# A change to a kernel

A Trainium2 kernel in raw Bass. Each change is traced through the code before it is run; then its result is given, and at the end why.

## The inputs

From the reference program:

~~~python
kernel_name = 'mk_macaron_d1_jaxref_r8_a5b7fc'
~~~

The reference program's inputs, by name, type and shape:

~~~text
L0_attn_x: float32 [1, 1024, 256]
L0_attn_Wq: float32 [256, 256]
L0_attn_Wk: float32 [256, 256]
L0_attn_Wv: float32 [256, 256]
L0_attn_Wo: float32 [256, 256]
L0_attn_norm_w: float32 [256]
L0_ffn_gate_w: float32 [16, 256]
L0_ffn_sgate_w: float32 [1, 256]
L0_ffn_w13: float32 [16, 352, 256]
L0_ffn_w2: float32 [16, 256, 176]
L0_ffn_shared_gate_up_w: float32 [1408, 256]
L0_ffn_shared_down_w: float32 [256, 704]
~~~

## The kernel

This version passes the check below. Parts that the changes do not touch are left out, as marked.

~~~python
from contextlib import ExitStack
import numpy as np
import concourse.bass as bass
from concourse import mybir
F32 = mybir.dt.float32
I32 = mybir.dt.int32
ALU = mybir.AluOpType
ACT = mybir.ActivationFunctionType
AX = mybir.AxisListType
P = 128
N = 1024
D = 256
KD = D // P
NT = N // P
HALF = 512
NE, TOPK = 16, 4
FE, FS = 176, 704
KE = FE // 2
NC = NE + 1
CH = 64
NH = 2
LN_EPS, RMS_EPS = 1e-5, 1e-6
# ... lines 23 to 29 stand in the diff
UNITS = 2 * NJ
C_ID, C_TRI, C_LE, C_SE, C_ST, C_SLOT, C_TILE = 0, 128, 384, 512, 640, 768, 768 + TL
C_ALL = C_TILE + TL
I_TOK, I_DUMP = 0, NT
I_ALL = NT + TL
def spread(a, axis, n):
    a = a.unsqueeze(axis)
    shape = list(a.shape)
    shape[axis] = n
    return a.broadcast_to(shape)
def macaron(nc, x, w13, w2, wsh1, wsh2, wgate, wkqv, woT, normw, consts, iconsts, out):
    ctx = ExitStack()
    def sb(name, shape, dt=F32):
        return ctx.enter_context(nc.sbuf_tensor(name, shape, dt))
    def sem(name):
        return ctx.enter_context(nc.semaphore(name))
    with ctx:
        ps = ctx.enter_context(nc.psum_tensor("ps", [P, 8, HALF], F32))
        slots_dram = nc.dram_tensor("slots", [SLOTS, ROW], F32, kind="Internal").ap()
        sums_dram = [[nc.dram_tensor(f"sums{f}_{a}", [N + P, D], F32, kind="Internal").ap() for a in range(NA)]
# ... lines 50 to 52 left out
        X = sb("X", [P, NT, D])
        XR = sb("XR", [P, NT, ROW])
        XT = sb("XT", [P, KD, N])
# ... lines 56 to 59 left out
        WG = sb("WG", [P, KD, NC])
        WA = sb("WA", [P, KD, 3 * D])
        WO = sb("WO", [P, NH, D])
        nw = sb("nw", [P, NH])
        eps_ln = sb("eps_ln", [P, 1])
        eps_rms = sb("eps_rms", [P, 1])
        one = sb("one", [P, 1])
        ones = sb("ones", [P, P])
        zeros = sb("zeros", [P, ROW])
        warm = sb("warm", [P, HALF], mybir.dt.bfloat16)
        st6 = sb("st6", [P, NT, 6])
        mv = sb("mv", [P, NT, 2])
        lnv = sb("lnv", [P, NT])
        rstd = sb("rstd", [P, NT])
# ... lines 74 to 102 left out
        xt = [area(2048 + h * D, D) for h in range(2)]
        sg = [area(2560 + h * FE, FE) for h in range(2)]
        hm = [area(2560 + (2 + h) * FE, FE) for h in range(2)]
        ht = [ar[0:KE, 3264 + h * D:3264 + (h + 1) * D] for h in range(2)]
        xs_all = sb("xs", [P, NX * ROW])
# ... lines 108 to 115 stand in the diff
        E1 = sb("E1", [P, NH, N])
        V = back
        steps = sb("steps", [P, D])
# ... lines 119 to 126 stand in the diff
        rl = sb("rl", [P, NT])
        rr = sb("rr", [P, NT])
        ident = cst[:, C_ID:C_ID + P]
        tri2 = cst[:, C_TRI:C_TRI + NH * P].bitcast(I32)
# ... lines 131 to 137 left out
        s_x = [sem(f"s_x{q}") for q in range(4)]
        s_cst, s_wg, s_ws, s_we, s_wa, s_fill, s_zero, s_out = (
            sem(n) for n in "s_cst s_wg s_ws s_we s_wa s_fill s_zero s_out".split())
        s_set, s_ids = sem("s_set"), sem("s_ids")
        s_mv, s_ln, s_rs, s_xn, s_tp, s_xc = (sem(n) for n in "s_mv s_ln s_rs s_xn s_tp s_xc".split())
        s_lg, s_lgc, s_ex, s_sgx, s_sel, s_rank, s_pos, s_disp, s_tab, s_chain = (
            sem(n) for n in "s_lg s_lgc s_ex s_sgx s_sel s_rank s_pos s_disp s_tab s_chain".split())
        s_ug, s_uu, s_usi, s_uh, s_u2, s_xsh = (sem(n) for n in "s_ug s_uu s_usi s_uh s_u2 s_xsh".split())
        s_xs = [sem(f"s_xs{i}") for i in range(NX)]
        s_tx, s_xtc, s_l1, s_sil, s_hm, s_ht, s_htc, s_l2, s_y = (
            sem(n) for n in "s_tx s_xtc s_l1 s_sil s_hm s_ht s_htc s_l2 s_y".split())
# ... lines 149 to 156 stand in the diff
        block = ctx.enter_context(nc.Block())
        def wait(eng, s, v):
            if v > 0:
                eng.wait_ge(s, v)
        def half(h):
            return slice(h * HALF, (h + 1) * HALF)
        def tok(t):
            return slice(t * P, (t + 1) * P)
# ... lines 165 to 175 stand in the diff
            return len(range(a, TL, NA))
        @block.sync
        def _(sp):
            for q in range(4):
                sp.dma_start(X[:, 2 * q:2 * q + 2, :], x[:, 2 * q:2 * q + 2, :]).then_inc(s_x[q], 16)
            sp.dma_start(cst[:, :], consts).then_inc(s_cst, 16)
            sp.dma_start(ics[:, :], iconsts).then_inc(s_cst, 16)
            sp.dma_start(WG[:, :, :], wgate).then_inc(s_wg, 16)
            sp.dma_start(WS1[:, :, :, :], wsh1).then_inc(s_ws, 16)
            sp.dma_start(WS2[:, :, :], wsh2).then_inc(s_ws, 16)
            sp.wait_ge(s_set, 1)
            sp.dma_start(slots_dram.rearrange("(t p) n -> p t n", p=P), spread(zeros[:, :], 1, TL)).then_inc(s_fill, 16)
            for e in range(0, NE, 4):
                sp.dma_start(W13[:, e:e + 4, :, :], w13[:, e:e + 4, :, :]).then_inc(s_we, 16)
# ... lines 190 to 196 stand in the diff
            sp.dma_start(nw[:, :], normw).then_inc(s_wa, 16)
            for f in range(2):
                sp.wait_ge(s_disp, 16 * NT * TOPK * (f + 1))
                for i in range(TL):
                    wait(sp, s_hm, TL * f + i - NX + 1)
# ... lines 202 to 211 stand in the diff
            sp.wait_ge(s_out, 16 * NT)
        @block.tensor
        def _(pe):
            def keep_warm(n, bank):
                for _ in range(n):
# ... lines 217 to 223 stand in the diff
            def logits(f, t):
                pe.wait_ge(s_xc, NT * 2 * f + t + 1)
                for k in range(KD):
                    mm = pe.matmul(ps[:, 2, t * NC:(t + 1) * NC], XT[:, k, tok(t)], WG[:, k, :], start=k == 0, stop=k == KD - 1)
                if t == NT - 1:
                    mm.then_inc(s_lg, 1)
            def ranks(f):
                pe.wait_ge(s_sel, f + 1)
                pe.matmul(ps[:, 3, 0:NT * NE], ones[:, :], upto[:, :, :].rearrange("p e t -> p t e"), start=True, stop=False)
                pe.matmul(ps[:, 3, 0:NT * NE], minus_later, gt[:, :, :].rearrange("p t e -> p (t e)"), start=False, stop=True)
                pe.matmul(ps[:, 3, NT * NE:NT * NE + NE], ones[:, :], upto[:, :, NT - 1], start=True, stop=True).then_inc(s_rank, 1)
            def unit_in(f, u):
# ... lines 236 to 238 left out
                wait(pe, s_uh, UNITS * f + u - 1)
                last = j == NJ - 1
                for k in range(KD):
                    mm = pe.matmul(ps[:, 4 + u % 2, :], WS1[:, k, 2 * (NJ - 1) if last else j, :], XT[:, k, half(h)],
                                   start=k == 0, stop=k == KD - 1)
                mm.then_inc(s_ug, 1)
                if not last:
                    for k in range(KD):
                        mm = pe.matmul(ps[:, 6 + u % 2, :], WS1[:, k, NJ - 1 + j, :], XT[:, k, half(h)],
                                       start=k == 0, stop=k == KD - 1)
                    mm.then_inc(s_uu, 1)
            def unit_out(f, u):
# ... lines 251 to 257 left out
                rows = slice(0, LAST if j == NJ - 1 else P)
                for i in range(4):
                    mm = pe.matmul(ps[:, 2 * h + i // 2, i % 2 * D:(i % 2 + 1) * D], Hs[u % 2][rows, tok(i)], WS2[rows, j, :],
                                   start=j == 0 and i % 2 == 0, stop=j == NJ - 1, skip_group_check=True)
                mm.then_inc(s_u2, 1)
            def slot_turn(f, i):
# ... lines 264 to 267 left out
                for k in range(KD):
                    mm = pe.transpose(ps[:, i % 2, k * P:(k + 1) * P], xs[i % NX][:, k * P:(k + 1) * P], ident)
                mm.then_inc(s_tx, 1)
            def slot_in(f, i, e):
# ... lines 272 to 278 left out
                for k in range(KD):
                    w = W13[:, bass.ds(e, 1), k, :].rearrange("p a n -> p (a n)")
                    mm = pe.matmul(ps[:, 4 + i % 2, 0:2 * FE], xt[i % 2][:, k * P:(k + 1) * P], w, start=k == 0, stop=k == KD - 1)
                mm.then_inc(s_l1, 1)
            def slot_hidden(f, i):
                pe.wait_ge(s_hm, TL * f + i + 1)
                wait(pe, s_htc, TL * f + i - 1)
                for c in range(2):
                    mm = pe.transpose(ps[0:KE, 6 + i % 2, c * P:(c + 1) * P], hm[i % 2][:, c * KE:(c + 1) * KE], ident)
                mm.then_inc(s_ht, 1)
            def slot_out(f, i, e):
                if i < 2:
                    pe.wait_ge(s_xsh, NT * (f + 1))
                wait(pe, s_y, TL * f + i - 1)
                pe.wait_ge(s_htc, TL * f + i + 1)
                for c in range(2):
                    w = W2[:, bass.ds(e, 1), c, :].rearrange("p a n -> p (a n)")
                    mm = pe.matmul(ps[:, 2 + i % 2, 0:D], ht[i % 2][:, c * P:(c + 1) * P], w, start=c == 0, stop=c == 1)
                mm.then_inc(s_l2, 1)
            def expert(i):
# ... lines 299 to 312 stand in the diff
                unit_out(f, 0)
                for u in range(2, UNITS):
                    unit_in(f, u)
                    unit_out(f, u - 1)
# ... lines 317 to 332 left out
            def attention():
                pe.wait_ge(s_wa, 48)
                for t in range(NT):
                    turned(1, t)
                def project(h, e, cols, bank, done):
                    for k in range(KD):
                        mm = pe.matmul(ps[:, bank + 2 * h + e, :], WA[:, k, cols + e * P:cols + (e + 1) * P], XT[:, k, half(h)],
                                       start=k == 0, stop=k == KD - 1)
                    mm.then_inc(done, 1)
                for cols, bank, done in ((0, 0, a_kp), (D, 4, a_qp)):
                    for h in range(2):
                        pe.wait_ge(s_xc, NT + (4 * h + 4 if cols == 0 else NT))
                        for e in range(NH):
                            project(h, e, cols, bank, done)
                for t in range(NT):
                    pe.wait_ge(a_sk, t // 2 + 1)
                    for k in range(KD):
                        mm = pe.matmul(ps[:, t // 2, t % 2 * D:(t % 2 + 1) * D], XT[:, k, tok(t)], WA[:, k, 2 * D:3 * D],
                                       start=k == 0, stop=k == KD - 1)
# ... lines 352 to 415 stand in the diff
            attention()
            ffn(1)
# ... lines 418 to 442 stand in the diff
                sgate = ps[:, 2, 0:NT * NC].rearrange("p (t c) -> p t c", c=NC)[:, :, NE]
                act.activation(sgt[:, :], sgate, ACT.Exp, scale=-1.0).then_inc(s_sgx, 1)
            def unit(f, u):
                act.wait_ge(s_ug, UNITS * f + u + 1)
                wait(act, s_uh, UNITS * f + u - 1)
                rows = slice(0, LAST if u % NJ == NJ - 1 else P)
                act.activation(Sg[u % 2][rows, :], ps[rows, 4 + u % 2, :], ACT.Silu).then_inc(s_usi, 1)
            def slots(f):
                def turned(i):
                    act.wait_ge(s_tx, TL * f + i + 1)
                    wait(act, s_l1, TL * f + i - 1)
                    act.activation(xt[i % 2], ps[:, i % 2, 0:D], ACT.Copy).then_inc(s_xtc, 1)
                def silu(i):
                    act.wait_ge(s_l1, TL * f + i + 1)
                    wait(act, s_hm, TL * f + i - 1)
                    act.activation(sg[i % 2], ps[:, 4 + i % 2, 0:FE], ACT.Silu).then_inc(s_sil, 1)
                turned(0)
                for i in range(TL):
                    silu(i)
# ... lines 462 to 468 stand in the diff
                slots(f)
# ... lines 470 to 503 stand in the diff
                    wait(act, f_y, t - 3)
                    out_t = ps[:, t % 2, 0:NH * P].rearrange("p (h n) -> p h n", h=NH)
# ... lines 506 to 539 stand in the diff
            act.preload_act_table_set("natural_log_exp_and_others")
            attention()
            ffn(1)
        @block.gpsimd
        def _(pool):
            def dispatch(f):
# ... lines 546 to 548 left out
                for t in range(NT):
                    for r in range(TOPK):
                        pool.indirect_dma_start(
                            out=slots_dram[:, :], out_offset=bass.IndirectOffsetOnAxis(ap=pos[:, t, r:r + 1], axis=0),
                            in_=XR[:, t, :], in_offset=None).then_inc(s_disp, 16)
            def gather_sums(f):
                pool.wait_ge(s_zero, 32 * NA)
                for i in range(TL):
                    a = i % NA
                    pool.wait_ge(s_y, TL * f + i + 1)
                    wait(pool, s_sum[a], 16 * (turns_of(a) * f + i // NA))
                    pool.indirect_dma_start(
                        out=sums_dram[f][a][:, :], out_offset=bass.IndirectOffsetOnAxis(ap=idx[:, i:i + 1], axis=0),
                        in_=ys[i % NY], in_offset=None, compute_op=ALU.add).then_inc(s_sum[a], 16)
            pool.memset(steps[:, :], 1.0).then_inc(a_steps, 1)
            pool.wait_ge(a_steps, 1)
            pool.memset(steps[:, :].rearrange("p (c n) -> p c n", n=CH)[:, :, 0], 0.0).then_inc(a_steps, 1)
# ... lines 566 to 587 stand in the diff
            dispatch(1)
            gather_sums(1)
        @block.vector
        def _(dve):
            chain = [0]
            def link(ins):
                chain[0] += 1
                ins.then_inc(s_chain, 1)
# ... lines 596 to 625 stand in the diff
                    dve.wait_ge(s_uu, ups(f, u))
                wait(dve, s_u2, UNITS * f + u - 1)
                if u % NJ < NJ - 1:
                    ins = dve.tensor_tensor(Hs[u % 2], ps[:, 6 + u % 2, :], Sg[u % 2], ALU.mult)
                else:
                    ins = dve.tensor_tensor(Hs[u % 2][0:LAST, :], ps[LAST:P, 4 + u % 2, :], Sg[u % 2][0:LAST, :], ALU.mult)
                ins.then_inc(s_uh, 1)
            def shared_sums(f, h):
                dve.wait_ge(s_u2, UNITS * f + NJ * (h + 1))
                for i in range(4):
                    t = 4 * h + i
                    dve.scalar_tensor_tensor(X[:, t, :], ps[:, 2 * h + i // 2, i % 2 * D:(i % 2 + 1) * D], gate[:, t:t + 1],
                                             X[:, t, :], ALU.mult, ALU.add).then_inc(s_xsh, 1)
            def choose(f):
                dve.wait_ge(s_lg, f + 1)
                logit = ps[:, 2, 0:NT * NC].rearrange("p (t c) -> p t c", c=NC)[:, :, 0:NE]
                link(dve.tensor_reduce(t1[:, :], logit, AX.X, ALU.max))
                dve.tensor_tensor(lg[:, :, :], logit, experts(t1[:, :]), ALU.subtract).then_inc(s_lgc, 1)
                dve.wait_ge(s_ex, f + 1)
                link(dve.tensor_reduce(t1[:, :], ex[:, :, :], AX.X, ALU.add))
                link(dve.reciprocal(t2[:, :], t1[:, :]))
                link(dve.tensor_tensor(pr[:, :, :], ex[:, :, :], experts(t2[:, :]), ALU.mult))
# ... lines 648 to 696 left out
            def slots(f):
# ... lines 698 to 700 left out
                def hidden(i, e):
# ... lines 702 to 705 left out
                    wait(dve, s_ht, TL * f + i - 1)
                    dve.scalar_tensor_tensor(hm[i % 2], ps[:, 4 + i % 2, FE:2 * FE], row[:, bass.ds(e + R_CF, 1)], sg[i % 2],
                                             ALU.mult, ALU.mult).then_inc(s_hm, 1)
                def turned(i):
                    dve.wait_ge(s_ht, TL * f + i + 1)
                    wait(dve, s_l2, TL * f + i - 1)
                    dve.tensor_copy(ht[i % 2], ps[0:KE, 6 + i % 2, 0:D]).then_inc(s_htc, 1)
                def result(i):
                    dve.wait_ge(s_l2, TL * f + i + 1)
                    if i >= NY:
                        a = (i - NY) % NA
                        dve.wait_ge(s_sum[a], 16 * (turns_of(a) * f + (i - NY) // NA + 1))
                    dve.tensor_copy(ys[i % NY], ps[:, 2 + i % 2, 0:D]).then_inc(s_y, 1)
                dve.wait_ge(s_tab, f + 1)
                e = expert(0)
                for i in range(TL):
                    hidden(i, e)
                    if i + 1 < TL:
                        e = expert(i + 1)
                    if i > 0:
# ... lines 726 to 740 stand in the diff
                unit(f, 0)
                unit(f, 1)
                tables(f)
                for u in range(2, NJ + 1):
                    unit(f, u)
                shared_sums(f, 0)
                for u in range(NJ + 1, UNITS):
# ... lines 748 to 755 stand in the diff
                    dve.tensor_tensor(Q[:, e, half(h)], ps[:, 4 + i, :], Q[:, e, half(h)], ALU.mult).then_inc(a_q, 1)
                for k in range(NH):
                    ins = dve.tensor_scalar(WO[:, k, :], WO[:, k, :], nw[:, k:k + 1], None, ALU.mult)
# ... lines 759 to 815 stand in the diff
            dve.memset(eps_ln[:, :], LN_EPS)
            dve.memset(eps_rms[:, :], RMS_EPS)
            dve.memset(one[:, :], 1.0).then_inc(s_set, 1)
# ... lines 819 to 832 stand in the diff
        return np.ascontiguousarray(w.reshape(-1, P, w.shape[1]).transpose(1, 0, 2))
    w13, w2 = a["L0_ffn_w13"], a["L0_ffn_w2"]
    sgu, sd = a["L0_ffn_shared_gate_up_w"], a["L0_ffn_shared_down_w"]
    whole = (NJ - 1) * P
    blocks = np.concatenate([sgu[:whole], sgu[FS:FS + whole], sgu[whole:FS], sgu[FS + whole:]])
# ... lines 838 to 844 stand in the diff
    c[:, C_TRI + P:C_TRI + 2 * P] = tri
    c[:, C_LE:C_LE + P] = -(s >= t).astype(np.float32)
    c[:, C_SE:C_SE + P] = t % NE != 0
    c[:, C_ST:C_ST + P] = t % NT != 0
    c[:, C_SLOT:C_SLOT + TL] = np.arange(TL) * P + s
    c[:, C_TILE:C_TILE + TL] = np.arange(TL)
    ic = np.zeros((P, I_ALL), np.int32)
    ic[:, I_TOK:I_TOK + NT] = np.arange(NT) * P + s
    ic[:, I_DUMP:I_DUMP + TL] = N + s
    return {
        "x": tiles(a["L0_attn_x"][0]),
        "w13": np.ascontiguousarray(w13.reshape(NE, 2 * FE, KD, P).transpose(3, 0, 2, 1)),
        "w2": np.ascontiguousarray(w2.reshape(NE, D, 2, KE).transpose(3, 0, 2, 1)),
        "wsh1": np.ascontiguousarray(wsh1),
        "wsh2": np.ascontiguousarray(wsh2),
        "wgate": tiles(np.concatenate([a["L0_ffn_gate_w"], a["L0_ffn_sgate_w"]]).T),
        "wkqv": tiles(np.concatenate([a["L0_attn_Wk"], a["L0_attn_Wq"], a["L0_attn_Wv"]]).T),
        "woT": tiles(a["L0_attn_Wo"].T),
        "normw": np.ascontiguousarray(a["L0_attn_norm_w"].reshape(NH, P).T),
# ... lines 864 to 876 left out
~~~

## The check

Each version is built for the chip and then run in the instruction-level simulator with its race detector on. The run must end, and the outputs must be finite and agree with the reference within bounds. A version can fail by a data race, a semaphore race, a deadlock, NaN or inf, wrong values, a read of memory that it has not written, or a refusal by the build. The simulator fills memory that was never written with NaN and refuses most reads of bytes that still belong to an earlier tile.

## Change 1, to the kernel above

~~~diff
--- before.py
+++ after.py
@@ -23,7 +23,7 @@
 TL = (TOPK * N + NE * (P - 1)) // P
 SLOTS = TL * P
 R_CF, R_ID, ROW = D, D + NE, D + NE + 4
-NA = 3
+NA = 2
 NX, NY = 3, 4
 NJ = 6
 LAST = FS - (NJ - 1) * P
@@ -108,8 +108,7 @@
         xs = [xs_all[:, i * ROW:(i + 1) * ROW] for i in range(NX)]
         ys = [area(3776 + i * D, D) for i in range(NY)]
         back = sb("back", [P, NT, D])
-        acb = [back[:, i * NA:(i + 1) * NA, :] for i in range(2)]
-        tmp = [back[:, 2 * NA + i, :] for i in range(2)]
+        acb = [back[:, i * 2 * NA:(i + 1) * 2 * NA, :].rearrange("p (a t) n -> p a t n", a=NA) for i in range(2)]
         A = area(0, 2 * N).rearrange("p (h n) -> p h n", h=NH)
         K = area(2 * N, 2 * N).rearrange("p (h n) -> p h n", h=NH)
         Q = area(4 * N, 2 * N).rearrange("p (h n) -> p h n", h=NH)
@@ -119,8 +118,12 @@
         Kg = [sb(f"Kg{p}", [P, NH, P]) for p in range(2)]
         Qd = [sb(f"Qd{p}", [P, NH, P]) for p in range(4)]
         Kt = [sb(f"Kt{p}", [P, D]) for p in range(2)]
-        U = [xs_all[:, i * D:(i + 1) * D].rearrange("p (h n) -> p h n", h=NH) for i in range(3)]
-        ST = [sb(f"ST{i}", [P, NH, P]) for i in range(6)]
+        U = [xs_all[:, i * D:(i + 1) * D].rearrange("p (h n) -> p h n", h=NH) for i in range(2)]
+        ST = [sb(f"ST{i}", [P, NH, P]) for i in range(3)]
+        lf = sb("lf", [P, NH, NT])
+        ls = sb("ls", [P, NH, NT])
+        lm = sb("lm", [P, NH, NT])
+        G = sb("G", [P, NH, NT])
         SM = [sb(f"SM{p}", [P, NH * P]) for p in range(3)]
         OT = [sb(f"OT{p}", [P, NH, P]) for p in range(4)]
         Os = [cmp[:, p * 16:(p + 1) * 16, :].rearrange("p t e -> p (t e)").rearrange("p (h n) -> p h n", h=NH) for p in range(2)]
@@ -149,8 +152,8 @@
         s_sum = [sem(f"s_sum{a}") for a in range(NA)]
         s_acb = [sem(f"s_acb{i}") for i in range(2)]
         s_tmp, s_xu = sem("s_tmp"), sem("s_xu")
-        a_kp, a_qp, a_sk, a_sq, a_q, a_wo = (sem("a_" + n) for n in "kp qp sk sq q wo".split())
-        a_steps, a_g, a_L, a_f, a_A, a_e = (sem("a_" + n) for n in "steps g L f A e".split())
+        a_kp, a_qp, a_sk, a_s2, a_sq, a_q, a_wo = (sem("a_" + n) for n in "kp qp sk s2 sq q wo".split())
+        a_steps, a_L, a_K, a_A, a_e = (sem("a_" + n) for n in "steps L K A e".split())
         a_vp, a_v, a_kg, a_qk, a_c, a_kt, a_sc, a_kv, a_sm, a_u, a_st, a_o, a_ow = (
             sem("a_" + n) for n in "vp v kg qk c kt sc kv sm u st o ow".split())
         f_sq, f_y, f_ln, f_r = (sem("f_" + n) for n in "sq y ln r".split())
@@ -165,11 +168,10 @@
         def quarter(q):
             return slice(q * D, (q + 1) * D)
         def t_bank(c, t):
-            return (6 if c == 1 else 0) + t % 2
-        def kv_bank(c):
-            return ps[:, 6 + c, 0:NH * P].rearrange("p (h n) -> p h n", h=NH)
-        def chunk_end(h, g):
-            return E1[:, h, (g + 1) * CH - 1:(g + 1) * CH]
+            return (t % 2, 6 + t % 2, 3)[c]
+        B_KT, B_SC, B_KV, B_Y = 4, 5, 6, 7
+        def rates_to(c, t):
+            return NT // 2 * c + (t // 2 + 1 if c < 2 else t + 1)
         def ups(f, u):
             return (NJ - 1) * (2 * f + u // NJ) + min(u % NJ + 1, NJ - 1)
         def turns_of(a):
@@ -190,7 +192,7 @@
             sp.dma_start(W2[:, :, :, :], w2).then_inc(s_we, 16)
             for f in range(2):
                 for a in range(NA):
-                    sp.dma_start(sums_dram[f][a].rearrange("(t p) n -> p t n", p=P),
+                    sp.dma_start(sums_dram[f][a][:, :].rearrange("(t p) n -> p t n", p=P),
                                  spread(zeros[:, 0:D], 1, NT + 1)).then_inc(s_zero, 16)
             sp.dma_start(WA[:, :, :], wkqv).then_inc(s_wa, 16)
             sp.dma_start(WO[:, :, :], woT).then_inc(s_wa, 16)
@@ -202,10 +204,11 @@
                     sp.dma_start(xs[i % NX], slots_dram[tok(i), :]).then_inc(s_xs[i % NX], 16)
                 for a in range(NA):
                     sp.wait_ge(s_sum[a], 16 * turns_of(a) * (f + 1))
-                for t in range(NT):
-                    wait(sp, s_tmp, NT * f + t - 1)
+                for q in range(NT // 2):
+                    wait(sp, s_xu, NT * 2 * f + 2 * q - 2 if q >= 2 else 0)
                     for a in range(NA):
-                        sp.dma_start(acb[t % 2][:, a, :], sums_dram[f][a][tok(t), :]).then_inc(s_acb[t % 2], 16)
+                        rows = sums_dram[f][a][2 * q * P:(2 * q + 2) * P, :].rearrange("(t p) n -> p t n", p=P)
+                        sp.dma_start(acb[q % 2][:, a, :, :], rows).then_inc(s_acb[q % 2], 16)
             for t in range(NT):
                 sp.wait_ge(s_xu, 2 * NT + t + 1)
                 sp.dma_start(out[tok(t), :], X[:, t, :]).then_inc(s_out, 16)
@@ -217,7 +220,7 @@
                     pe.matmul(ps[:, bank, :], warm[:, 0:P], warm[:, :], start=True, stop=True)
             def turned(c, t):
                 pe.wait_ge(s_xn, NT * c + t + 1)
-                wait(pe, s_xc, NT * c + t - 1)
+                wait(pe, s_xc, NT * c + t - (1 if c < 2 else 0))
                 for k in range(KD):
                     mm = pe.transpose(ps[:, t_bank(c, t), k * P:(k + 1) * P], XR[:, t, k * P:(k + 1) * P], ident)
                 mm.then_inc(s_tp, 1)
@@ -299,14 +302,14 @@
                 return nc.values_load(tab[0:1, i:i + 1], engines=[mybir.EngineType.PE], min_val=0, max_val=NE - 1,
                                       skip_runtime_bounds_check_because="a count of tiles, held at the last expert's number")
             def ffn(f):
-                for t in range(NT + 1):
-                    if t < NT:
-                        if f == 0 and t == 0:
-                            pe.wait_ge(s_cst, 32)
-                            pe.wait_ge(s_wg, 16)
-                        turned(2 * f, t)
-                    if t > 0:
-                        logits(f, t - 1)
+                if f == 0:
+                    pe.wait_ge(s_cst, 32)
+                    pe.wait_ge(s_wg, 16)
+                    for t in range(NT + 1):
+                        if t < NT:
+                            turned(0, t)
+                        if t > 0:
+                            logits(0, t - 1)
                 unit_in(f, 0)
                 unit_in(f, 1)
                 ranks(f)
@@ -352,64 +355,66 @@
                     if t % 2 == 1:
                         mm.then_inc(a_vp, 1)
                 pe.wait_ge(a_q, 4)
-                keep_warm(8, 4)
-                pe.wait_ge(a_v, NT // 2)
-                def turn_k(t, p):
+                keep_warm(8, B_KT)
+                def turn_k(t):
                     pe.wait_ge(a_kg, t + 1)
                     wait(pe, a_kt, t)
                     for h in range(NH):
-                        mm = pe.transpose(ps[:, 3, h * P:(h + 1) * P], Kg[p][:, h, :], ident)
+                        mm = pe.transpose(ps[:, B_KT, h * P:(h + 1) * P], Kg[t % 2][:, h, :], ident)
                     mm.then_inc(a_c, 1)
-                def scores(t, p):
+                def scores(t):
                     pe.wait_ge(a_qk, t + 1)
                     wait(pe, a_sm, t)
                     for h in range(NH):
-                        mm = pe.matmul(ps[:, 2, h * P:(h + 1) * P], Kg[p][:, h, :], Qd[t % 4][:, h, :], start=True, stop=True)
+                        mm = pe.matmul(ps[:, B_SC, h * P:(h + 1) * P], Kg[t % 2][:, h, :], Qd[t % 4][:, h, :], start=True, stop=True)
                     mm.then_inc(a_sc, 1)
-                def kv(t, p):
+                def kv(t):
                     pe.wait_ge(a_kt, t + 1)
-                    wait(pe, a_u, 2 * t)
+                    pe.wait_ge(a_v, t // 2 + 1)
+                    wait(pe, a_u, t)
                     for h in range(NH):
-                        for c in range(2):
-                            r = slice(c * CH, (c + 1) * CH)
-                            mm = pe.matmul(kv_bank(c)[:, h, :], Kt[p][r, h * P:(h + 1) * P], V[r, t, h * P:(h + 1) * P],
-                                           start=True, stop=True)
+                        mm = pe.matmul(ps[:, B_KV, h * P:(h + 1) * P], Kt[t % 2][:, h * P:(h + 1) * P], V[:, t, h * P:(h + 1) * P],
+                                       start=True, stop=True)
                     mm.then_inc(a_kv, 1)
                 def outputs(t):
                     pe.wait_ge(a_sm, t + 1)
                     wait(pe, a_ow, t - 1)
-                    pe.wait_ge(a_st, 2 * t + 1)
+                    pe.wait_ge(a_v, max(t // 2, t % 2) + 1)
+                    wait(pe, a_st, t)
                     for h in range(NH):
                         to = ps[:, t % 2, h * P:(h + 1) * P]
-                        mm = pe.matmul(to, V[:, t, h * P:(h + 1) * P], SM[t % 3][:, h * P:(h + 1) * P],
-                                       start=True, stop=False, skip_group_check=True)
-                        for c in range(2):
-                            g = 2 * t + c
-                            if g > 0:
-                                mm = pe.matmul(to[:, c * CH:(c + 1) * CH], ST[g % 6][:, h, :], Qd[t % 4][:, h, c * CH:(c + 1) * CH],
-                                               start=False, stop=c == 1, skip_group_check=True)
+                        mm = pe.matmul(to, V[:, t, h * P:(h + 1) * P], SM[t % 3][:, h * P:(h + 1) * P], start=True, stop=t == 0)
+                        if t > 0:
+                            mm = pe.matmul(to, ST[t % 3][:, h, :], Qd[t % 4][:, h, :], start=False, stop=True)
                     mm.then_inc(a_o, 1)
                 def product(t):
                     if t == 0:
                         pe.wait_ge(a_wo, 1)
                     pe.wait_ge(a_ow, t + 1)
+                    wait(pe, s_xu, NT + t if t > 0 else 0)
+                    for k in range(NH):
+                        pe.matmul(ps[:, B_Y, 0:D], OT[t % 4][:, k, :], WO[:, k, :], start=k == 0, stop=k == NH - 1)
                     pe.wait_ge(f_sq, t + 1)
-                    wait(pe, s_xu, NT + t - 1)
                     for k in range(NH):
-                        pe.matmul(ps[:, 4 + t % 2, 0:D], OT[t % 4][:, k, :], WO[:, k, :], start=k == 0, stop=k == NH - 1)
-                    for k in range(NH):
-                        mm = pe.matmul(ps[:, 4 + t % 2, D:D + 1], Os[t % 2][:, k, :], ones[:, 0:1], start=k == 0, stop=k == NH - 1)
+                        mm = pe.matmul(ps[:, B_Y, D:D + 1], Os[t % 2][:, k, :], ones[:, 0:1], start=k == 0, stop=k == NH - 1)
                     mm.then_inc(f_y, 1)
-                for t in range(NT + 3):
-                    if t < NT:
-                        turn_k(t, t % 2)
-                        scores(t, t % 2)
-                    if 1 <= t <= NT:
-                        kv(t - 1, (t - 1) % 2)
-                    if 2 <= t < NT + 2:
-                        outputs(t - 2)
-                    if t >= 3:
-                        product(t - 3)
+                for i in range(NT + 6):
+                    if i < NT:
+                        turn_k(i)
+                    if 1 <= i < NT:
+                        kv(i - 1)
+                    if i < NT:
+                        scores(i)
+                    if 1 <= i <= NT:
+                        outputs(i - 1)
+                    if 2 <= i < NT + 2:
+                        product(i - 2)
+                    if i == 5:
+                        pe.wait_ge(a_v, NT // 2)
+                    if 5 <= i < NT + 5:
+                        turned(2, i - 5)
+                    if i >= 6:
+                        logits(1, i - 6)
             pe.wait_ge(s_set, 1)
             keep_warm(6, 3)
             ffn(0)
@@ -418,25 +423,25 @@
         @block.scalar
         def _(act):
             chain = [0]
+            def rates(c, t, n):
+                some = slice(t, t + n)
+                act.wait_ge(s_mv, NT * c + t + n)
+                act.activation(lnv[:, some], mv[:, some, 1], ACT.Ln, bias=eps_ln[:, :]).then_inc(s_ln, 1)
+                act.wait_ge(s_ln, rates_to(c, t))
+                act.activation(rstd[:, some], lnv[:, some], ACT.Exp, scale=-0.5).then_inc(s_rs, 1)
+            def copied(c, t):
+                act.wait_ge(s_tp, NT * c + t + 1)
+                src = ps[:, t_bank(c, t), 0:D].rearrange("p (k n) -> p k n", k=KD)
+                act.activation(XT[:, :, tok(t)], src, ACT.Copy).then_inc(s_xc, 1)
             def norm(c):
-                def rates(q):
-                    two = slice(2 * q, 2 * q + 2)
-                    act.wait_ge(s_mv, NT * c + 2 * q + 2)
-                    act.activation(lnv[:, two], mv[:, two, 1], ACT.Ln, bias=eps_ln[:, :]).then_inc(s_ln, 1)
-                    act.wait_ge(s_ln, NT // 2 * c + q + 1)
-                    act.activation(rstd[:, two], lnv[:, two], ACT.Exp, scale=-0.5).then_inc(s_rs, 1)
-                def copied(t):
-                    act.wait_ge(s_tp, NT * c + t + 1)
-                    src = ps[:, t_bank(c, t), 0:D].rearrange("p (k n) -> p k n", k=KD)
-                    act.activation(XT[:, :, tok(t)], src, ACT.Copy).then_inc(s_xc, 1)
-                rates(0)
-                rates(1)
+                rates(c, 0, 2)
+                rates(c, 2, 2)
                 for q in range(2, 4):
-                    copied(2 * q - 4)
-                    copied(2 * q - 3)
-                    rates(q)
+                    copied(c, 2 * q - 4)
+                    copied(c, 2 * q - 3)
+                    rates(c, 2 * q, 2)
                 for t in range(4, NT):
-                    copied(t)
+                    copied(c, t)
             def router(f):
                 act.wait_ge(s_lgc, f + 1)
                 act.activation(ex[:, :, :], lg[:, :, :], ACT.Exp).then_inc(s_ex, 1)
@@ -462,7 +467,8 @@
                     if i + 1 < TL:
                         turned(i + 1)
             def ffn(f):
-                norm(2 * f)
+                if f == 0:
+                    norm(0)
                 router(f)
                 for u in range(UNITS):
                     unit(f, u)
@@ -470,34 +476,39 @@
             def attention():
                 norm(1)
                 act.preload_act_table(ACT.Sigmoid)
-                for to, bank, done, out_done in ((A, 0, a_kp, a_sk), (Q, 4, a_qp, a_sq)):
-                    for h in range(2):
-                        for e in range(NH):
-                            act.wait_ge(done, 2 * h + e + 1)
-                            act.activation(to[:, e, half(h)], ps[:, bank + 2 * h + e, :], ACT.Sigmoid).then_inc(out_done, 1)
+                for i in range(5):
+                    if i < 4:
+                        h, e = i // 2, i % 2
+                        act.wait_ge(a_kp, i + 1)
+                        act.activation(A[:, e, half(h)], ps[:, i, :], ACT.Sigmoid).then_inc(a_sk, 1)
+                    if i > 0:
+                        h, e = (i - 1) // 2, (i - 1) % 2
+                        act.wait_ge(a_sk, i)
+                        act.activation(E1[:, e, half(h)], A[:, e, half(h)], ACT.Sigmoid).then_inc(a_s2, 1)
+                for i in range(4):
+                    h, e = i // 2, i % 2
+                    act.wait_ge(a_qp, i + 1)
+                    act.activation(Q[:, e, half(h)], ps[:, 4 + i, :], ACT.Sigmoid).then_inc(a_sq, 1)
                 act.preload_act_table_set("natural_log_exp_and_others")
                 def logs(q):
-                    g = A[:, :, quarter(q)]
-                    act.wait_ge(a_sk, 4)
-                    act.activation(g, g, ACT.Exp, scale=-1.0).then_inc(a_g, 1)
-                    act.wait_ge(a_g, q + 1)
-                    act.activation(g, g, ACT.Ln, bias=one[:, :]).then_inc(a_L, 1)
-                    act.wait_ge(a_L, q + 1)
-                    act.activation(K[:, :, quarter(q)], g, ACT.Exp, scale=-1.0).then_inc(a_f, 1)
+                    act.wait_ge(a_s2, 4 if q > 1 else 2)
+                    act.activation(A[:, :, quarter(q)], E1[:, :, quarter(q)], ACT.Ln).then_inc(a_L, 1)
                 def decays(q):
                     act.wait_ge(a_A, q + 1)
                     a = A[:, :, quarter(q)]
-                    act.activation(E1[:, :, quarter(q)], a, ACT.Exp, scale=-1.0)
-                    act.activation(a, a, ACT.Exp).then_inc(a_e, 1)
-                def turned(t, p):
+                    some = slice(max(2 * q, 1), 2 * q + 2)
+                    act.activation(E1[:, :, quarter(q)], a, ACT.Exp)
+                    act.activation(G[:, :, some], lm[:, :, some], ACT.Exp)
+                    act.activation(a, a, ACT.Exp, scale=-1.0).then_inc(a_e, 1)
+                def keys(t):
                     act.wait_ge(a_c, t + 1)
                     wait(act, a_kv, t - 1)
-                    act.activation(Kt[p][:, :], ps[:, 3, 0:D], ACT.Copy).then_inc(a_kt, 1)
-                def states(g):
-                    act.wait_ge(a_u, g)
-                    wait(act, a_o, (g - 6) // 2 + 1)
+                    act.activation(Kt[t % 2][:, :], ps[:, B_KT, 0:D], ACT.Copy).then_inc(a_kt, 1)
+                def state(t):
+                    act.wait_ge(a_u, t)
+                    wait(act, a_o, t - 2)
                     for h in range(NH):
-                        ins = act.activation(ST[g % 6][:, h, :], U[(g - 1) % 3][:, h, :], ACT.Copy, scale=chunk_end(h, g - 1))
+                        ins = act.activation(ST[t % 3][:, h, :], U[(t - 1) % 2][:, h, :], ACT.Copy, scale=G[:, h, t:t + 1])
                     ins.then_inc(a_st, 1)
                 def outputs(t):
                     act.wait_ge(a_o, t + 1)
@@ -506,34 +517,34 @@
                     act.activation(OT[t % 4][:, :, :], out_t, ACT.Copy).then_inc(a_ow, 1)
                 def rms(t):
                     act.wait_ge(f_y, t + 1)
-                    act.activation(rl[:, t:t + 1], ps[:, 4 + t % 2, D:D + 1], ACT.Ln, bias=eps_rms[:, :], scale=1.0 / D).then_inc(f_ln, 1)
+                    act.activation(rl[:, t:t + 1], ps[:, B_Y, D:D + 1], ACT.Ln, bias=eps_rms[:, :], scale=1.0 / D).then_inc(f_ln, 1)
                     act.wait_ge(f_ln, t + 1)
                     act.activation(rr[:, t:t + 1], rl[:, t:t + 1], ACT.Exp, scale=-0.5).then_inc(f_r, 1)
-                def step(t):
-                    if t < NT:
-                        turned(t, t % 2)
-                    if 1 <= t <= NT:
-                        states(2 * t - 1)
-                        if t < NT:
-                            states(2 * t)
-                    if 2 <= t < NT + 2:
-                        outputs(t - 2)
-                    if t >= 4:
-                        rms(t - 4)
+                def step(i):
+                    if i < NT:
+                        keys(i)
+                    if 4 <= i < NT + 4:
+                        rates(2, i - 4, 1)
+                    if 1 <= i < NT:
+                        state(i)
+                    if 1 <= i <= NT:
+                        outputs(i - 1)
+                    if 5 <= i < NT + 5:
+                        copied(2, i - 5)
+                    if 2 <= i < NT + 2:
+                        rms(i - 2)
                 logs(0)
+                logs(1)
                 decays(0)
-                logs(1)
+                logs(2)
+                logs(3)
+                decays(1)
                 step(0)
-                decays(1)
+                decays(2)
                 step(1)
-                logs(2)
-                step(2)
-                decays(2)
-                logs(3)
-                step(3)
                 decays(3)
-                for t in range(4, NT + 4):
-                    step(t)
+                for i in range(2, NT + 5):
+                    step(i)
             act.preload_act_table_set("natural_log_exp_and_others")
             act.wait_ge(s_set, 1)
             ffn(0)
@@ -566,22 +577,23 @@
             def attention():
                 def grown(t):
                     pool.wait_ge(a_e, t // 2 + 1)
+                    pool.wait_ge(a_K, t // 4 + 1)
                     wait(pool, a_sc, t - 1)
                     pool.tensor_tensor(Kg[t % 2][:, :, :], K[:, :, tok(t)], A[:, :, tok(t)], ALU.mult).then_inc(a_kg, 1)
                 def decayed(t):
+                    pool.wait_ge(a_q, 2 * (t // 4) + 2)
                     wait(pool, a_o, t - 3)
                     pool.tensor_tensor(Qd[t % 4][:, :, :], Q[:, :, tok(t)], E1[:, :, tok(t)], ALU.mult).then_inc(a_qk, 1)
                 def squares(t):
                     pool.wait_ge(a_ow, t + 1)
                     wait(pool, f_y, t - 1)
                     pool.tensor_tensor(Os[t % 2], OT[t % 4][:, :, :], OT[t % 4][:, :, :], ALU.mult).then_inc(f_sq, 1)
-                pool.wait_ge(a_q, 4)
-                for t in range(NT + 3):
-                    if t < NT:
-                        grown(t)
-                        decayed(t)
-                    if t >= 3:
-                        squares(t - 3)
+                for i in range(NT + 2):
+                    if i < NT:
+                        grown(i)
+                        decayed(i)
+                    if i >= 2:
+                        squares(i - 2)
             dispatch(0)
             gather_sums(0)
             attention()
@@ -596,30 +608,26 @@
                 dve.wait_ge(s_chain, chain[0])
             def experts(a):
                 return spread(a, 2, NE)
-            def norm(c):
-                def stats(t):
-                    if c == 0:
-                        dve.wait_ge(s_x[t // 2], 16)
-                    else:
-                        dve.wait_ge(s_xu, NT * (c - 1) + t + 1)
-                    link(dve.bn_stats(st6[:, t, :], X[:, t, :]))
-                    dve.bn_aggr(mv[:, t, :], st6[:, t, :]).then_inc(s_mv, 1)
-                def scale(t):
-                    dve.wait_ge(s_rs, NT // 2 * c + t // 2 + 1)
-                    dve.wait_ge(s_mv, NT * c + t + 1)
-                    dve.tensor_scalar(XR[:, t, 0:D], X[:, t, :], mv[:, t, 0:1], rstd[:, t:t + 1], ALU.subtract, ALU.mult).then_inc(s_xn, 1)
-                return stats, scale
-            def norm_all(c):
-                stats, scale = norm(c)
-                for t in range(4):
-                    stats(t)
-                for q in range(2, 4):
-                    scale(2 * q - 4)
-                    scale(2 * q - 3)
-                    stats(2 * q)
-                    stats(2 * q + 1)
-                for t in range(4, NT):
-                    scale(t)
+            def stats(c, t):
+                if c == 0:
+                    dve.wait_ge(s_x[t // 2], 16)
+                else:
+                    dve.wait_ge(s_xu, NT * (c - 1) + t + 1)
+                link(dve.bn_stats(st6[:, t, :], X[:, t, :]))
+                dve.bn_aggr(mv[:, t, :], st6[:, t, :]).then_inc(s_mv, 1)
+            def scale(c, t):
+                dve.wait_ge(s_rs, rates_to(c, t))
+                dve.wait_ge(s_mv, NT * c + t + 1)
+                dve.tensor_scalar(XR[:, t, 0:D], X[:, t, :], mv[:, t, 0:1], rstd[:, t:t + 1], ALU.subtract, ALU.mult).then_inc(s_xn, 1)
+            def norm(c, added):
+                for t in range(NT):
+                    added(t)
+                    stats(c, t)
+                    if t >= 3 and t % 2 == 1:
+                        scale(c, t - 3)
+                        scale(c, t - 2)
+                scale(c, NT - 2)
+                scale(c, NT - 1)
             def unit(f, u):
                 dve.wait_ge(s_usi, UNITS * f + u + 1)
                 if u % NJ < NJ - 1:
@@ -726,15 +734,13 @@
                         result(i - 1)
                     turned(i)
                 result(TL - 1)
-            def combine(f):
-                for t in range(NT):
-                    dve.wait_ge(s_acb[t % 2], 16 * NA * (NT // 2 * f + t // 2 + 1))
-                    wait(dve, s_xu, 2 * NT * f + t - 1)
-                    dve.tensor_tensor(tmp[t % 2], acb[t % 2][:, 0, :], acb[t % 2][:, 1, :], ALU.add)
-                    dve.wait_ge(s_xsh, NT * f + t + 1)
-                    dve.tensor_tensor(X[:, t, :], X[:, t, :], acb[t % 2][:, 2, :], ALU.add).then_inc(s_tmp, 1)
-                    dve.wait_ge(s_tmp, NT * f + t + 1)
-                    dve.tensor_tensor(X[:, t, :], X[:, t, :], tmp[t % 2], ALU.add).then_inc(s_xu, 1)
+            def combine(f, t):
+                q = t // 2
+                dve.wait_ge(s_acb[q % 2], 16 * NA * (NT // 4 * f + q // 2 + 1))
+                dve.wait_ge(s_xsh, NT * f + t + 1)
+                dve.tensor_tensor(X[:, t, :], X[:, t, :], acb[q % 2][:, 0, t % 2, :], ALU.add).then_inc(s_tmp, 1)
+                dve.wait_ge(s_tmp, NT * f + t + 1)
+                dve.tensor_tensor(X[:, t, :], X[:, t, :], acb[q % 2][:, 1, t % 2, :], ALU.add).then_inc(s_xu, 1)
             def ffn(f):
                 choose(f)
                 places(f)
@@ -748,8 +754,10 @@
                     unit(f, u)
                 shared_sums(f, 1)
                 slots(f)
-                combine(f)
             def attention():
+                for h in range(2):
+                    dve.wait_ge(a_s2, 2 * h + 2)
+                    dve.tensor_scalar(K[:, :, half(h)], E1[:, :, half(h)], -1.0, 1.0, ALU.mult, ALU.add).then_inc(a_K, 1)
                 for i in range(4):
                     h, e = i // 2, i % 2
                     dve.wait_ge(a_sq, i + 1)
@@ -759,57 +767,55 @@
                 ins.then_inc(a_wo, 1)
                 dve.wait_ge(a_steps, 2)
                 def sums(q):
-                    dve.wait_ge(a_f, q + 1)
-                    f = K[:, :, quarter(q)]
-                    dve.tensor_scalar(f, f, -1.0, 1.0, ALU.mult, ALU.add)
+                    dve.wait_ge(a_L, q + 1)
                     for h in range(NH):
                         a = A[:, h, quarter(q)]
                         ins = dve.tensor_tensor_scan(a, steps[:, :], a, 0.0, ALU.mult, ALU.add)
-                    ins.then_inc(a_A, 1)
+                    link(ins)
+                    a = A[:, :, quarter(q)].rearrange("p h (t n) -> p h t n", n=P)
+                    two = slice(2 * q, 2 * q + 2)
+                    dve.tensor_copy(ls[:, :, two], a[:, :, :, P - 1])
+                    link(dve.tensor_copy(lf[:, :, two], a[:, :, :, CH - 1]))
+                    dve.tensor_tensor(a[:, :, :, 0:CH], a[:, :, :, 0:CH], spread(lf[:, :, two], 3, CH), ALU.subtract)
+                    some = slice(max(2 * q, 1), 2 * q + 2)
+                    past = slice(max(2 * q, 1) - 1, 2 * q + 1)
+                    dve.tensor_tensor(lm[:, :, some], ls[:, :, past], lf[:, :, some], ALU.add).then_inc(a_A, 1)
                 def values(b):
                     dve.wait_ge(a_vp, b + 1)
                     dve.tensor_copy(V[:, 2 * b:2 * b + 2, :], ps[:, b, :].rearrange("p (t n) -> p t n", n=D)).then_inc(a_v, 1)
                 def masked(t):
                     dve.wait_ge(a_sc, t + 1)
                     wait(dve, a_o, t - 2)
-                    dve.copy_predicated(SM[t % 3][:, :], tri2, ps[:, 2, 0:NH * P]).then_inc(a_sm, 1)
-                def sums_to(g):
-                    if g % 2 == 0:
-                        dve.wait_ge(a_kv, g // 2 + 1)
-                    wait(dve, a_st, g - 2)
-                    kv = kv_bank(g % 2)
-                    if g == 0:
+                    dve.copy_predicated(SM[t % 3][:, :], tri2, ps[:, B_SC, 0:NH * P]).then_inc(a_sm, 1)
+                def summed(t):
+                    dve.wait_ge(a_kv, t + 1)
+                    wait(dve, a_st, t - 1)
+                    kv = ps[:, B_KV, 0:NH * P].rearrange("p (h n) -> p h n", h=NH)
+                    if t == 0:
                         dve.tensor_copy(U[0], kv).then_inc(a_u, 1)
-                        return
-                    dve.wait_ge(a_u, g)
-                    for h in range(NH):
-                        ins = dve.scalar_tensor_tensor(U[g % 3][:, h, :], U[(g - 1) % 3][:, h, :], chunk_end(h, g - 1), kv[:, h, :],
-                                                       ALU.mult, ALU.add)
-                    ins.then_inc(a_u, 1)
+                    else:
+                        dve.wait_ge(a_u, t)
+                        for h in range(NH):
+                            ins = dve.scalar_tensor_tensor(U[t % 2][:, h, :], U[(t - 1) % 2][:, h, :], G[:, h, t:t + 1], kv[:, h, :],
+                                                           ALU.mult, ALU.add)
+                        ins.then_inc(a_u, 1)
                 def added(t):
                     dve.wait_ge(f_r, t + 1)
-                    dve.scalar_tensor_tensor(X[:, t, :], ps[:, 4 + t % 2, 0:D], rr[:, t:t + 1], X[:, t, :],
+                    dve.scalar_tensor_tensor(X[:, t, :], ps[:, B_Y, 0:D], rr[:, t:t + 1], X[:, t, :],
                                              ALU.mult, ALU.add).then_inc(s_xu, 1)
-                def step(t):
-                    if t < NT:
-                        masked(t)
-                    if 1 <= t <= NT:
-                        sums_to(2 * t - 2)
-                        if t < NT:
-                            sums_to(2 * t - 1)
-                    if t >= 4:
-                        added(t - 4)
-                sums(0)
-                for b in range(4):
-                    values(b)
-                sums(1)
-                step(0)
-                step(1)
-                sums(2)
-                step(2)
-                sums(3)
-                for t in range(3, NT + 4):
-                    step(t)
+                for q in range(4):
+                    sums(q)
+                    values(q)
+                for i in range(NT + 4):
+                    if i < NT:
+                        masked(i)
+                    if 1 <= i < NT:
+                        summed(i - 1)
+                    if 3 <= i < NT + 3:
+                        added(i - 3)
+                        stats(2, i - 3)
+                    if i >= 4:
+                        scale(2, i - 4)
             dve.memset(zeros[:, :], 0.0)
             dve.memset(warm[:, :], 0.0)
             dve.memset(ones[:, :], 1.0)
@@ -819,14 +825,15 @@
             for a in range(3):
                 dve.memset(SM[a][:, :], 0.0)
             dve.memset(XR[:, :, R_ID:ROW], 0.0)
-            norm_all(0)
+            norm(0, lambda t: None)
             dve.wait_ge(s_cst, 32)
             dve.tensor_copy(XR[:, :, R_ID:R_ID + 1].bitcast(I32), token_no.unsqueeze(2)).then_inc(s_ids, 1)
             ffn(0)
-            norm_all(1)
+            norm(1, lambda t: combine(0, t))
             attention()
-            norm_all(2)
             ffn(1)
+            for t in range(NT):
+                combine(1, t)
 def layout(inputs):
     a = {k: np.asarray(v) for k, v in inputs.items()}
     def tiles(w):
@@ -838,7 +845,7 @@
     wsh1 = blocks.reshape(2 * NJ - 1, P, KD, P).transpose(3, 2, 0, 1)
     wsh2 = np.concatenate([sd.T, np.zeros((NJ * P - FS, D), sd.dtype)]).reshape(NJ, P, D).transpose(1, 0, 2)
     s, t = np.arange(P)[:, None], np.arange(P)[None, :]
-    tri = ((s // CH == t // CH) & (s <= t)).astype(np.float32)
+    tri = (s <= t).astype(np.float32)
     c = np.zeros((P, C_ALL), np.float32)
     c[:, C_ID:C_ID + P] = np.eye(P)
     c[:, C_TRI:C_TRI + P] = tri
~~~

### Trace

1. The diff, hunk by hunk.
- NA 3→2; `acb` becomes two [P, 2, 2, D] views of `back`; `tmp` goes.
- U has 2 slots, ST 3; new `lf`, `ls`, `lm`, `G`; semaphores `a_s2`, `a_K` are new, `a_g`, `a_f` go.
- `t_bank` gives pass 2 bank 3; KT/SC/KV/Y use banks 4, 5, 6, 7; `rates_to`.
- sync: `acb` loads in tile pairs, gated by `s_xu`.
- tensor: pass 2 transposes and logits move into attention, which works in tiles of 128.
- scalar: double Sigmoid, Ln, `G`, `keys`, `state`, new step order. Pool: new waits. Vector: fused norm/combine, recentred sums, new steps.
- layout: `tri` is a full causal 128×128.

2. NA=2. TL = 6128//128 = 47, so turns are 24 and 23. `s_zero` receives 2·2·16 = 64 = `32 * NA`. `result(4)` waits `s_sum[0]` for 16·1, the scatter of tile 0, which used `ys[0]`. The last, i=46, has a=0 and turn 22, the scatter of tile 42. The counts agree.

3. Can a load overwrite an unread `acb`? Pair q puts 32 on `s_acb[q%2]`; `combine` waits 32·(2f+q//2+1): 32, 32, 64, 64, then 96 to 128. At q=2 sync waits `s_xu` for 16f+2, both tiles of pair 0; at q=3 for 16f+4. Each semaphore has only one pair outstanding. At f=1, q=0 lands on V; `s_sum` for f=1 is reached only through routing that follows the last attention tile. The views cover back tiles 0-3 and 4-7.

4. Norm counters. `s_rs` gets 4, 4, 8; `rates_to(1,0)`=5, `rates_to(2,0)`=9, `rates_to(2,7)`=16. In `norm(1)`, scales 0,1 follow combine 3; combines 0 and 1 alone free pair 2. Scalar issues rates for 0-3 before `copied(0)`, and rates 4,5 after `copied(1)`, whose scale is already issued. No circle.

5. Arithmetic. Before, A held softplus(-sigmoid) = -log f and K ended as 1-f. Now E1 = sigmoid(A) = f, A = Ln(E1), K = -E1+1. The scan still resets each 64 columns. With S1 = `lf`, S2 = `ls`, first-half values become L-S1 and second-half values stay L: the log decay measured from the tile's middle. Qd takes exp(b), Kg exp(-b), so the score has exp(b_i-b_j), right under `s <= t`. `lm[t] = ls[t-1] + lf[t]` moves the state from one middle to the next. q=0 gives some=1:2, past=0:1; q=1 gives 2:4 and 1:3; q=3 gives 6:8 and 5:7. Index 0 of G is never read.

6. Overflow? f = sigmoid(sigmoid) exceeds 0.5, so |log f| < 0.693 and each half stays under exp(44.4). A score above the diagonal could near exp(88.7) only with every gate at the bound; with gates near 0.62 it is about exp(61), finite. `copy_predicated` drops those, and SM was zeroed. Nothing printed shows inputs at the bound, but this remains a value risk.

7. Sums on VectorE. The Trainium skill's VectorE page warns that same-engine read-after-write needs a semaphore. `link(ins)` closes scan→copies; `link(dve.tensor_copy(ls...` is not how it is written: the link sits on the later `lf` copy, and the FIFO makes it cover `ls` too. The subtract reads linked `lf`; `lm` reads linked values, not the subtract. Its `a_A` follows the subtract in the same queue. Operands have three free dims: 2, 2, 64.

8. Who reads E1 when decays overwrites it? K's two tensor_scalars precede `sums(0)`, hence `a_A`. `logs` waits `a_s2` 2 or 4, both heads of its half. Pool waits `a_K` t//4+1 and `a_q` 2 or 4, and `a_e` for A and E1.

9. Is G stale as ScalarE's scale? `state(2)` waits `a_u` 2, whereas G[2] comes from `decays(1)`. But `keys(2)` stands before it: `a_c` 3 → `a_kg` 3 → `a_e` 2. The same holds for 4 and 6. VectorE's `summed(t)` waits `a_kv` t+1, behind the same chain.

10. State slots. `summed(t)` overwrites U[t%2], read by `state(t-1)`, and waits `a_st` t-1. `state(t)` overwrites ST[t%3] after `a_o` t-2, that is outputs(t-3). PE outputs(7) waits `a_st` 7; kv stops at 6, summed at 6. Kt waits `a_kv` t-1, SM `a_o` t-2, Kg `a_sc` t-1 with scores issued after turn_k, Qd `a_o` t-3.

11. Banks; the PSUM page says two engines may not touch one bank × quadrant at once.
- Banks 0,1: outputs(0), (1) wait `a_v` 1, 2, and V's own pair; later ones `a_ow` t-1.
- Bank 2 (logits) and 3 (transposes): `a_v` 4 at i=5; turned(2,t) waits `s_xc` 16+t.
- Banks 4-7: Q projections end with `a_q` 4. turn_k waits `a_kt` t, scores `a_sm` t, kv `a_u` t.
- Bank 7: product(t) waits `s_xu` 8+t, added(t-1), itself after rms through `f_r`. The D column starts its group after the first is complete.
- No PE wait names `a_kt` 8 before unit_in(1,0) writes bank 4. Does that race? keys(7) precedes copied(2,7) on ScalarE, and logits(1,7) waits `s_xc` 24. Closed.

12. Copies for pass 2 overwrite XT; copied(2,0) follows a PE transpose issued after all V projections. mv and rstd of pass 1 were consumed before its `s_xn`. The waits of unit_out before banks 0-3 are in left-out lines.

13. Deadlock. At i: PE turn_k(i) needs keys(i-1); product(i-2) needs outputs(i-2) from scalar step i-1 and added(i-3) from vector trip i. added(i-3) needs rms(i-3), scalar step i-1; that step's copied(2,i-6) needs PE trip i-1's turned, whose scale was vector trip i-2. Vector trip i's masked(i), summed(i-1) need scores and kv of PE trip i, issued before product. scale(2,i-4) needs rates in scalar step i, behind keys(i) only. Every edge points backwards or earlier in the same trip. Opening: decays(0) needs `a_A` 1, then logs 2,3 feed sums 2,3. step(0) needs only `a_kg` 1.

14. Tail: PE runs to i=13 (logits 7), scalar to 12 (copied 7), vector to 11 (scale 7), Pool to 9 (squares 7). All eight tiles are served.

15. Nothing found stays open. The riskiest new access is G read as a scale pointer on its writer's own engine, closed by the `a_c` wait in `keys(t)`; next is exponent range. A pass is forecast.

Verdict before the run: it passes the check (chance of passing: 86 in 100).

### Result

The version passed the check. It also gave the right result on a Trainium2 chip.

## Why change 1 passed

A near version failed with a data race:

~~~text
PsumBankConflict: PSUM bank conflict (core 0): PE WRITE(ps) and the earlier Activation READ(ps) both use PSUM bank 0, partitions 0-31, and nothing orders them: the earlier instruction is Activation instruction #141 and engine PE is only synchronized with Activation instructions through #140.
Prior Instruction I-5392 : ACT Activation wait:S[a_kp]>=1 out=[dt.float32@ar_set:[[6144, 128], [1, 512]]] in=[dt.float32@ps_set:[[4096, 128], [1, 512]], 0, 1, 0] func=ActivationFunctionType.Sigmoid  update:S[a_sk]++1
[cut]
~~~

From that version to this one:

~~~diff
--- before.py
+++ after.py
@@ -349,4 +349,5 @@
                             project(h, e, cols, bank, done)
                 for t in range(NT):
+                    pe.wait_ge(a_sk, t // 2 + 1)
                     for k in range(KD):
                         mm = pe.matmul(ps[:, t // 2, t % 2 * D:(t % 2 + 1) * D], XT[:, k, tok(t)], WA[:, k, 2 * D:3 * D],
~~~

The easiest break is reuse of PSUM banks 0 to 3 in attention. `project` fills bank i for K, ScalarE reads it in the rewritten loop with `act.activation(A[:, e, half(h)], ps[:, i, :], ACT.Sigmoid).then_inc(a_sk, 1)`, and the V matmuls write `ps[:, t // 2, ...]`. In the passing version `pe.wait_ge(a_sk, t // 2 + 1)` holds tiles 0 and 1 until bank 0 is read, and tiles 6 and 7 until `a_sk` is 4. The second Sigmoid in that loop reads `A`, not PSUM, so one `a_sk` count still means one bank read.

The near version lacks just that wait. Its message names a PE write and an Activation read of bank 0, and prints the Sigmoid I-5392 with `wait:S[a_kp]>=1` and `S[a_sk]++1`. PE was synchronized with Activation only through #140, one short of #141. The PE write is the first V matmul: it stands right behind the missing wait, and no other PE write to bank 0 comes between it and the K projection that this Sigmoid reads. The rule is in the message and in the Trainium skill's PSUM page: two engines on one bank and quadrant need an order.

Later reuse is closed too: `outputs` waits on `a_v`, turned tiles on `a_v` 4 and `s_xc`, and bank `B_Y` on `s_xu`. `G` is ready for `state` through `keys(t)`, whose `a_c` wait leads back to `a_e`.

The trace in hindsight. The forecast was right. Steps 9 to 11 carry most of it, but step 11 never tests the V matmuls against the Sigmoid reads of banks 0 to 3, the hazard shown by the near version.
Step 6, "could near exp(88.7)": the widest pair, rows 0 and 127, spans 63 + 64 = 127 gates, so about exp(88.0).
Step 13, "step(0) needs only `a_kg` 1": `turn_k(0)` also stands behind `pe.wait_ge(a_q, 4)`; VectorE issues those products before `sums(0)`, so no circle arises.
Step 15, "Nothing found stays open": step 6 left a value risk, and step 12 rested on left-out waits of `unit_out`. The runs settle both for the inputs tried; nothing printed shows gates at the bound among them.

To carry over. When one engine's PSUM reads are reordered or doubled, check that every later matmul into those banks still stands behind a wait on the count raised by the PSUM read itself, or on a later count that leads back to it, bank by bank, including writers that the diff leaves alone.
